# A change to a kernel

A Trainium2 kernel in raw Bass. Each change is traced through the code before it is run; then its result is given, and at the end why.

## The inputs

From the reference program:

~~~python
kernel_name = 'mk_rec_standalone_d1_rec_r8_31b990'
~~~

The reference program's inputs, by name, type and shape:

~~~text
r_numerical: float32 [512, 13]
r_cat_features: int32 [26, 512]
L0_rec_tables: float32 [26, 6250, 128]
L0_rec_w_wide: float32 [13, 1]
L0_rec_b_wide: float32 [1]
L0_rec_W1: float32 [3341, 256]
L0_rec_b1: float32 [256]
L0_rec_W2: float32 [256, 128]
L0_rec_b2: float32 [128]
L0_rec_W3: float32 [128, 1]
L0_rec_b3: float32 [1]
~~~

## The kernel

This version passes the check below.

~~~python
from contextlib import ExitStack
import concourse.bass as bass
from concourse import mybir
F32 = mybir.dt.float32
I32 = mybir.dt.int32
U8 = mybir.dt.uint8
ALU = mybir.AluOpType
ACT = mybir.ActivationFunctionType
P = 128
LATE_TABLES = (23, 24)
LATE = len(LATE_TABLES)
SLOTS = 6
BY_SYNC = [(0, 2), (0, 3)]
BY_SCALAR = [(0, 1)]
REGS = 32
ROWS_A_STEP = 4
PICK_TABLE = 12
PICK_RING = 6
PICK_PIECE = 4
W1_CUTS = [0, 2, 8, 17, 26]
def build(nc, num, cat, tables, w_wide, b_wide, W1, b1, W2, b2, W3, b3, out):
    B, NUM = num.shape
    T, V, D = tables.shape
    H1, H2 = W2.shape
    CH = B // P
    KH = H1 // P
    K0 = NUM + 1
    BODY = T - LATE
    TILES = LATE * CH
    ROW = D * 4
    PER = V // P
    REST = V - PER * P
    BLOCKS = PER + 1
    HALF = CH // 2
    HW = HALF * P
    PIECES = PER // PICK_PIECE + 1
    assert 0 < REST <= P and PER % PICK_PIECE == 0
    assert LATE == 2 and B == CH * P and D == P and H2 == P and KH == 2 and T * CH <= P and W1_CUTS[-1] == T
    assert all(t == 0 for t, c in BY_SYNC + BY_SCALAR)
    OTHERS = [t for t in range(1, T) if t not in LATE_TABLES and t != PICK_TABLE]
    PARTS = [(t, q) for t in OTHERS[:-4] for q in range(2)] + [(0, 0)]
    PARTS += [(t, q) for t in OTHERS[-4:-1] for q in range(2)] + [(0, 1)]
    PARTS += [(t, q) for t in OTHERS[-1:] for q in range(2)]
    LAST = len(PARTS)
    assert HALF == 2 and LAST == (BODY - 1) * 2 and PARTS[0][1] == 0 and PARTS[1][1] == 1
    PICK_PARTS = (2, LAST - 8)
    PICK_END = LAST - 7
    def tiles(i):
        t, q = PARTS[i]
        return [(t, q + 2 * j) for j in range(HALF)]
    def blocks(i):
        lo, hi = PICK_PARTS
        return range((i - lo) * BLOCKS // (hi - lo), (i + 1 - lo) * BLOCKS // (hi - lo)) if lo <= i < hi else range(0)
    def rows_apart(t, c):
        return (t, c) in BY_SYNC + BY_SCALAR
    BODY_TILES = [(0, 0)] + [tile for i in range(LAST) for tile in tiles(i) if tile != (0, 0) and not rows_apart(*tile)]
    assert BODY_TILES[1] == (1, 0)
    def part_of(t, c):
        return PARTS.index((t, c % 2))
    def by_pool(i):
        return sum(not rows_apart(t, c) for t, c in tiles(i))
    rows = tables.rearrange("t v d -> (t v) d")
    row_bytes = tables.bitcast(U8).rearrange("t v d -> t (v d)")
    ctx = ExitStack()
    with ctx:
        def sb(name, shape, dt=F32):
            return ctx.enter_context(nc.sbuf_tensor(name, shape, dt))
        def bank(name):
            return ctx.enter_context(nc.psum_tensor(name, [P, 512], F32))
        def sem(name):
            return ctx.enter_context(nc.semaphore(name))
        def chunk(c):
            return slice(c * P, (c + 1) * P)
        def late_turn(n):
            return turn[(LAST + n) % 2][:, 0:P]
        def first_half(k, q):
            return first_layer[k][q][:, 0:HW]
        def first_chunk(k, c):
            return first_layer[k][c % 2][:, chunk(c // 2)]
        def second_chunk(c):
            return first_layer[0][c % 2][:, HW + c // 2 * P:HW + (c // 2 + 1) * P]
        def total_of(c):
            return total[c % 2][:, 0:D]
        def by_halves(ap):
            return ap.rearrange("x (j q p) -> x q j p", j=HALF, q=2)
        def sum_chunk(c):
            return emb_sum[:, c % 2, chunk(c // 2)]
        first_cat = sb("first_cat", [P, 1], I32)
        next_cat = sb("next_cat", [P, 1], I32)
        next_lim = sb("next_lim", [P, 1])
        next_neg = sb("next_neg", [P, 1])
        next_sum = sb("next_sum", [P, 1])
        next_row = sb("next_row", [P, 1], I32)
        first_lim = sb("first_lim", [P, 1])
        first_neg = sb("first_neg", [P, 1])
        first_row = sb("first_row", [P, 1], I32)
        cat_sb = sb("cat_sb", [T * CH, P], I32)
        cat_lim = sb("cat_lim", [T * CH, P])
        cat_neg = sb("cat_neg", [T * CH, P])
        cat_row = sb("cat_row", [T * CH, P])
        cat_byte = sb("cat_byte", [T * CH, P], I32)
        base = sb("base", [P, T, CH], I32)
        row_idx = sb("row_idx", [P, T * CH], I32)
        ident = sb("ident", [P, P])
        w1 = sb("w1", [P, T, H1])
        w1_num = sb("w1_num", [NUM, H1])
        vec_rows = sb("vec_rows", [KH + 2, P])
        vec_cols = sb("vec_cols", [P, KH + 2])
        b1_col, b2_col, w3_col = vec_cols[:, 0:KH], vec_cols[:, KH:KH + 1], vec_cols[:, KH + 1:KH + 2]
        ones = sb("ones", [P, D])
        w3_wide = sb("w3_wide", [P, D])
        w_wide_sb = sb("w_wide_sb", [K0, 1])
        w2 = sb("w2", [P, KH, H2])
        b3_sb = sb("b3_sb", [P, 1])
        table_warm = sb("table_warm", [1, 1])
        num_sb = sb("num_sb", [P, CH, K0])
        num_t = sb("num_t", [K0, B])
        wide = sb("wide", [P, CH])
        emb = sb("emb", [P, T, CH, D])
        emb_t = sb("emb_t", [P, SLOTS, HW])
        emb_sum = sb("emb_sum", [P, 2, HW])
        late_t = sb("late_t", [P, TILES, P])
        h1 = sb("h1", [P, KH, B])
        h2 = sb("h2", [H2, B])
        y = sb("y", [P, CH, D])
        block_rows = sb("block_rows", [P, BLOCKS, D])
        pick_cat = sb("pick_cat", [P, B], I32)
        pick_lim = sb("pick_lim", [P, B])
        pick_neg = sb("pick_neg", [P, B])
        row_int = sb("row_int", [P, BLOCKS], I32)
        row_no = sb("row_no", [P, BLOCKS])
        hot = sb("hot", [P, PICK_RING, B])
        pick_t = sb("pick_t", [P, B])
        first_layer = [[bank(f"first_layer{k}_{q}") for q in range(2)] for k in range(KH)]
        turn = [bank(f"turn{i}") for i in range(2)]
        total = [bank(f"total{i}") for i in range(2)]
        idx_bank, num_bank = total
        pick_bank, pick_row = total
        wide_cols, vec_place = total[0][:, 0:CH], total[0][:, CH:CH + KH + 2]
        first_loaded = sem("first_loaded")
        next_loaded = sem("next_loaded")
        cat_loaded = sem("cat_loaded")
        num_loaded = sem("num_loaded")
        w1_num_loaded = sem("w1_num_loaded")
        small_loaded = sem("small_loaded")
        w1_loaded = [sem(f"w1_loaded{i}") for i in range(len(W1_CUTS) - 1)]
        ident_steps = sem("ident_steps")
        base_ready = sem("base_ready")
        ones_ready = sem("ones_ready")
        vecs_ready = sem("vecs_ready")
        w3_ready = sem("w3_ready")
        first_steps = sem("first_steps")
        next_steps = sem("next_steps")
        cat_steps = sem("cat_steps")
        index_turned = sem("index_turned")
        rows_ready = sem("rows_ready")
        bytes_ready = sem("bytes_ready")
        fetched = {tile: sem(f"fetched{tile[0]}_{tile[1]}") for tile in BY_SYNC + BY_SCALAR}
        pick_cat_loaded = sem("pick_cat_loaded")
        blocks_loaded = [sem(f"blocks_loaded{i}") for i in range(PIECES)]
        row_int_ready = sem("row_int_ready")
        row_no_ready = sem("row_no_ready")
        pick_steps = sem("pick_steps")
        hot_ready = sem("hot_ready")
        hot_used = sem("hot_used")
        pick_copied = sem("pick_copied")
        pick_added = sem("pick_added")
        num_turned = sem("num_turned")
        num_copied = sem("num_copied")
        wide_done = sem("wide_done")
        vecs_turned = sem("vecs_turned")
        wide_ready = sem("wide_ready")
        gathered = [sem(f"gathered{t}_{q}") for t, q in PARTS]
        turned = sem("turned")
        copied = sem("copied")
        added = sem("added")
        used = sem("used")
        late_gathered = [sem(f"late_gathered{n}") for n in range(TILES)]
        late_turned = sem("late_turned")
        late_copied = sem("late_copied")
        late_added = sem("late_added")
        h1_low_done = sem("h1_low_done")
        h1_high_done = sem("h1_high_done")
        h1_low_ready = sem("h1_low_ready")
        h1_high_ready = sem("h1_high_ready")
        h2_done = sem("h2_done")
        h2_ready = sem("h2_ready")
        final_done = sem("final_done")
        y_ready = sem("y_ready")
        stored = sem("stored")
        SMALL = 7
        def load_piece(eng, i):
            lo, hi = i * PICK_PIECE, (i + 1) * PICK_PIECE
            if hi <= PER:
                eng.dma_start(block_rows[:, lo:hi, :],
                              tables[PICK_TABLE, 0:PER * P, :].rearrange("(p j) d -> p j d", j=PER)[:, lo:hi, :]
                              ).then_inc(blocks_loaded[i], 16)
            else:
                eng.dma_start(block_rows[0:REST, PER, :], tables[PICK_TABLE, PER * P:V, :]).then_inc(blocks_loaded[i], 16)
        def load_places(eng, t, c, lo):
            regs = [eng.alloc_register(f"at{c}_{lo + i}") for i in range(REGS)]
            eng.load(regs, cat_byte[t * CH + c:t * CH + c + 1, lo:lo + REGS])
            return regs
        def fetch_row(eng, reg, t, c, b):
            at = eng.snap(reg, donate=True, min_val=0, max_val=(V - 1) * ROW)
            eng.dma_start(emb[b:b + 1, t, c, :].bitcast(U8), row_bytes[t:t + 1, bass.ds(at, ROW)]
                          ).then_inc(fetched[t, c], 16)
        block = ctx.enter_context(nc.Block(no_gpsimd_drain=True))
        @block.sync
        def _(sp):
            with nc.allow_non_contiguous_dma(reason="one index for each partition"):
                sp.dma_start(first_cat[:, :], cat[0:1, 0:P].rearrange("a p -> p a")).then_inc(first_loaded, 16)
                sp.dma_start(next_cat[:, :], cat[1:2, 0:P].rearrange("a p -> p a")).then_inc(next_loaded, 16)
            for i, loaded in enumerate(w1_loaded):
                lo, hi = W1_CUTS[i], W1_CUTS[i + 1]
                sp.dma_start(w1[:, lo:hi, :], W1[NUM + lo * D:NUM + hi * D, :].rearrange("(t d) n -> d t n", d=D)
                             ).then_inc(loaded, 16)
            sp.wait_ge(bytes_ready, 1)
            for t, c in BY_SYNC:
                for lo in range(0, P, REGS):
                    regs = load_places(sp, t, c, lo)
                    for i in range(REGS):
                        fetch_row(sp, regs[i], t, c, lo + i)
                    del regs
            for c in range(CH):
                sp.wait_ge(y_ready, c + 1)
                sp.dma_start(out[chunk(c), :], y[:, c, :]).then_inc(stored, 16)
            sp.wait_ge(stored, 16 * CH)
        @block.gpsimd
        def _(gp):
            nc.gpsimd.memset(ident[:, :], 0.0).then_inc(ident_steps, 1)
            gp.wait_ge(ident_steps, 1)
            nc.gpsimd.affine_select(out=ident[:, :], in_=ident[:, :], compare_op=ALU.not_equal, fill=1.0,
                                    base=0, pattern=[[-1, P]], channel_multiplier=1).then_inc(ident_steps, 1)
            nc.gpsimd.iota(base[:, :, :], pattern=[[V, T], [0, CH]], base=0,
                           channel_multiplier=0).then_inc(base_ready, 1)
            nc.gpsimd.iota(row_int[:, 0:PER], pattern=[[1, PER]], base=0, channel_multiplier=PER
                           ).then_inc(row_int_ready, 1)
            nc.gpsimd.iota(row_int[:, PER:BLOCKS], pattern=[[1, 1]], base=PER * P, channel_multiplier=1
                           ).then_inc(row_int_ready, 1)
            def gather(t, c, index, landed):
                nc.gpsimd.indirect_dma_start(emb[:, t, c, :], None, rows, bass.IndirectOffsetOnAxis(ap=index, axis=0)
                                             ).then_inc(landed, 16)
            def column(t, c):
                return row_idx[:, t * CH + c:t * CH + c + 1]
            gp.wait_ge(first_steps, 3)
            gather(0, 0, first_row[:, :], gathered[part_of(0, 0)])
            gp.wait_ge(next_steps, 4)
            gather(1, 0, next_row[:, :], gathered[part_of(1, 0)])
            gp.wait_ge(rows_ready, 1)
            for t, c in BODY_TILES[2:]:
                gather(t, c, column(t, c), gathered[part_of(t, c)])
            for n in range(TILES):
                c, g = divmod(n, LATE)
                gather(LATE_TABLES[g], c, column(LATE_TABLES[g], c), late_gathered[n])
        @block.tensor
        def _(pe):
            pe.wait_ge(ident_steps, 2)
            pe.wait_ge(cat_steps, 3)
            nc.tensor.transpose(idx_bank[:, 0:T * CH], cat_row[:, :],
                                ident[0:T * CH, 0:T * CH]).then_inc(index_turned, 1)
            pe.wait_ge(num_loaded, 16)
            pe.wait_ge(ones_ready, 1)
            for c in range(CH):
                mm = nc.tensor.transpose(num_bank[0:K0, chunk(c)], num_sb[:, c, :], ident[:, :])
            mm.then_inc(num_turned, 1)
            pe.wait_ge(num_copied, 1)
            pe.wait_ge(w1_num_loaded, 16)
            for q in range(2):
                cols = by_halves(num_t[0:NUM, :])[:, q, :, :]
                for k in range(KH):
                    nc.tensor.matmul(first_half(k, q), w1_num[:, chunk(k)], cols, start=True, stop=True)
            def turn_part(i):
                if by_pool(i):
                    pe.wait_ge(gathered[i], 16 * by_pool(i))
                if i >= 2:
                    pe.wait_ge(added, i - 1)
                for j, (t, c) in enumerate(tiles(i)):
                    if (t, c) in fetched:
                        pe.wait_ge(fetched[t, c], 16 * P)
                    mm = nc.tensor.transpose(turn[i % 2][:, chunk(j)], emb[:, t, c, :], ident[:, :])
                mm.then_inc(turned, 1)
            def wait_w1(t, seen=set()):
                part = max(i for i, lo in enumerate(W1_CUTS) if lo <= t)
                if part not in seen:
                    pe.wait_ge(w1_loaded[part], 16)
                    seen.add(part)
            def sum_part(i):
                t, q = PARTS[i]
                wait_w1(t)
                pe.wait_ge(copied, i + 1)
                for k in range(KH):
                    mm = nc.tensor.matmul(first_half(k, q), w1[:, t, chunk(k)], emb_t[:, i % SLOTS, :],
                                          start=False, stop=False, skip_group_check=True)
                mm.then_inc(used, 1)
            def pick_block(j):
                if j == 0:
                    pe.wait_ge(vecs_ready, 1)
                if j % PICK_PIECE == 0:
                    pe.wait_ge(blocks_loaded[j // PICK_PIECE], 16)
                pe.wait_ge(hot_ready, j + 1)
                n = P if j < PER else REST
                mm = nc.tensor.matmul(pick_bank[:, :], block_rows[0:n, j, :], hot[0:n, j % PICK_RING, :],
                                      start=(j == 0), stop=(j == PER))
                mm.then_inc(hot_used, 1)
            def sum_picked():
                pe.wait_ge(pick_copied, 1)
                wait_w1(PICK_TABLE)
                for q in range(2):
                    for k in range(KH):
                        nc.tensor.matmul(first_half(k, q), w1[:, PICK_TABLE, chunk(k)], by_halves(pick_t[:, :])[:, q, :, :],
                                         start=False, stop=False, skip_group_check=True)
            def small_products():
                pe.wait_ge(small_loaded, 16 * SMALL)
                for c in range(CH):
                    mm = nc.tensor.matmul(wide_cols[:, c:c + 1], num_t[:, chunk(c)], w_wide_sb[:, :],
                                          start=True, stop=True)
                mm.then_inc(wide_done, 1)
                nc.tensor.transpose(vec_place, vec_rows[:, :],
                                    ident[0:KH + 2, 0:KH + 2]).then_inc(vecs_turned, 1)
            turn_part(0)
            for i in range(LAST):
                if i + 1 < LAST:
                    turn_part(i + 1)
                for j in blocks(i):
                    pick_block(j)
                if i + 1 < LAST:
                    sum_part(i)
                if i == PICK_PARTS[0] - 1:
                    small_products()
                if i == PICK_END:
                    sum_picked()
            def turn_tile(n):
                c, g = divmod(n, LATE)
                pe.wait_ge(late_gathered[n], 16)
                if n < 2:
                    pe.wait_ge(added, LAST - 1 + n)
                else:
                    pe.wait_ge(late_added, n - 1)
                nc.tensor.transpose(late_turn(n), emb[:, LATE_TABLES[g], c, :], ident[:, :]
                                    ).then_inc(late_turned, 1)
            def sum_tile(n):
                c, g = divmod(n, LATE)
                pe.wait_ge(late_copied, n + 1)
                if c >= 2:
                    pe.wait_ge(h2_ready, c - 1)
                for k, done in enumerate([h1_low_done, h1_high_done]):
                    mm = nc.tensor.matmul(first_chunk(k, c), w1[:, LATE_TABLES[g], chunk(k)], late_t[:, n, :],
                                          start=False, stop=False, skip_group_check=True)
                    if g == LATE - 1:
                        mm.then_inc(done, 1)
            def begin_total(c):
                pe.wait_ge(late_added, (c + 1) * LATE)
                if c >= 2:
                    pe.wait_ge(y_ready, c - 1)
                nc.tensor.matmul(total_of(c), sum_chunk(c), ident[:, :], start=True, stop=False, skip_group_check=True)
            def layer2(c):
                for k, ready in enumerate([h1_low_ready, h1_high_ready]):
                    pe.wait_ge(ready, c + 1)
                    mm = nc.tensor.matmul(second_chunk(c), w2[:, k, :], h1[:, k, chunk(c)],
                                          start=False, stop=False, skip_group_check=True)
                mm.then_inc(h2_done, 1)
            def layer3(c):
                pe.wait_ge(h2_ready, c + 1)
                if c == 0:
                    pe.wait_ge(w3_ready, 1)
                nc.tensor.matmul(total_of(c), h2[:, chunk(c)], w3_wide[:, :],
                                 start=False, stop=True, skip_group_check=True).then_inc(final_done, 1)
            for c in range(CH):
                n = c * LATE
                turn_tile(n)
                if c == 0:
                    sum_part(LAST - 1)
                else:
                    sum_tile(n - 1)
                    begin_total(c - 1)
                if c >= 2:
                    layer3(c - 2)
                turn_tile(n + 1)
                sum_tile(n)
                if 1 <= c < CH - 1:
                    layer2(c - 1)
            sum_tile(TILES - 1)
            layer2(CH - 2)
            layer2(CH - 1)
            layer3(CH - 2)
            begin_total(CH - 1)
            layer3(CH - 1)
        @block.vector
        def _(dve):
            nc.vector.memset(num_sb[:, :, NUM:K0], 1.0).then_inc(ones_ready, 1)
            nc.vector.memset(ones[:, :], 1.0).then_inc(ones_ready, 1)
            dve.wait_ge(first_loaded, 16)
            nc.vector.tensor_scalar(first_lim[:, :], first_cat[:, :], float(-V), float(V - 1), ALU.max, ALU.min
                                    ).then_inc(first_steps, 1)
            nc.vector.tensor_scalar(first_neg[:, :], first_cat[:, :], 0.0, float(V), ALU.is_lt, ALU.mult
                                    ).then_inc(first_steps, 1)
            dve.wait_ge(first_steps, 2)
            nc.vector.tensor_tensor(first_row[:, :], first_neg[:, :], first_lim[:, :], ALU.add
                                    ).then_inc(first_steps, 1)
            dve.wait_ge(cat_loaded, 16)
            nc.vector.tensor_scalar(cat_lim[:, :], cat_sb[:, :], float(-V), float(V - 1), ALU.max, ALU.min
                                    ).then_inc(cat_steps, 1)
            nc.vector.tensor_scalar(cat_neg[:, :], cat_sb[:, :], 0.0, float(V), ALU.is_lt, ALU.mult
                                    ).then_inc(cat_steps, 1)
            dve.wait_ge(next_loaded, 16)
            nc.vector.tensor_scalar(next_lim[:, :], next_cat[:, :], float(-V), float(V - 1), ALU.max, ALU.min
                                    ).then_inc(next_steps, 1)
            nc.vector.tensor_scalar(next_neg[:, :], next_cat[:, :], 0.0, float(V), ALU.is_lt, ALU.mult
                                    ).then_inc(next_steps, 1)
            dve.wait_ge(cat_steps, 2)
            nc.vector.tensor_tensor(cat_row[:, :], cat_neg[:, :], cat_lim[:, :], ALU.add).then_inc(cat_steps, 1)
            dve.wait_ge(next_steps, 2)
            nc.vector.tensor_tensor(next_sum[:, :], next_neg[:, :], next_lim[:, :], ALU.add).then_inc(next_steps, 1)
            dve.wait_ge(next_steps, 3)
            nc.vector.tensor_scalar(next_row[:, :], next_sum[:, :], float(V), None, ALU.add).then_inc(next_steps, 1)
            dve.wait_ge(base_ready, 1)
            dve.wait_ge(index_turned, 1)
            nc.vector.tensor_tensor(row_idx[:, :], idx_bank[:, 0:T * CH], base[:, :, :].rearrange("p t c -> p (t c)"),
                                    ALU.add).then_inc(rows_ready, 1)
            nc.vector.tensor_scalar(cat_byte[:, :], cat_row[:, :], float(ROW), None, ALU.mult).then_inc(bytes_ready, 1)
            dve.wait_ge(num_turned, 1)
            nc.vector.tensor_copy(num_t[:, :], num_bank[0:K0, :]).then_inc(num_copied, 1)
            dve.wait_ge(row_int_ready, 2)
            nc.vector.tensor_copy(row_no[:, :], row_int[:, :]).then_inc(row_no_ready, 1)
            dve.wait_ge(pick_cat_loaded, 16)
            nc.vector.tensor_scalar(pick_lim[:, :], pick_cat[:, :], float(-V), float(V - 1), ALU.max, ALU.min
                                    ).then_inc(pick_steps, 1)
            dve.wait_ge(pick_steps, 1)
            nc.vector.tensor_scalar(pick_neg[:, :], pick_lim[:, :], 0.0, float(V), ALU.is_lt, ALU.mult
                                    ).then_inc(pick_steps, 1)
            dve.wait_ge(pick_steps, 2)
            nc.vector.tensor_tensor(pick_row[:, :], pick_neg[:, :], pick_lim[:, :], ALU.add).then_inc(pick_steps, 1)
            dve.wait_ge(pick_steps, 3)
            dve.wait_ge(row_no_ready, 1)
            def hot_block(j):
                if j >= PICK_RING:
                    dve.wait_ge(hot_used, j - PICK_RING + 1)
                nc.vector.tensor_scalar(hot[:, j % PICK_RING, :], pick_row[:, :], row_no[:, j:j + 1], None, ALU.is_equal
                                        ).then_inc(hot_ready, 1)
            def small_steps():
                dve.wait_ge(wide_done, 1)
                dve.wait_ge(vecs_turned, 1)
                dve.wait_ge(small_loaded, 16 * SMALL)
                nc.vector.tensor_scalar(wide[:, :], wide_cols, 0.0, b3_sb[:, 0:1], ALU.max, ALU.add
                                        ).then_inc(wide_ready, 1)
                nc.vector.tensor_copy(vec_cols[:, :], vec_place).then_inc(vecs_ready, 1)
                dve.wait_ge(vecs_ready, 1)
                dve.wait_ge(ones_ready, 2)
                nc.vector.tensor_scalar(w3_wide[:, :], ones[:, :], w3_col, None, ALU.mult).then_inc(w3_ready, 1)
            for j in blocks(PICK_PARTS[0]):
                hot_block(j)
            for i, (_, q) in enumerate(PARTS):
                dve.wait_ge(turned, i + 1)
                if i >= SLOTS:
                    dve.wait_ge(used, i - SLOTS + 1)
                nc.vector.tensor_copy(emb_t[:, i % SLOTS, :], turn[i % 2][:, 0:HW]).then_inc(copied, 1)
                if i < 2:
                    nc.vector.tensor_copy(emb_sum[:, q, :], turn[i][:, 0:HW]).then_inc(added, 1)
                else:
                    dve.wait_ge(added, i)
                    if i > PICK_END:
                        dve.wait_ge(pick_added, 2)
                    nc.vector.tensor_tensor(emb_sum[:, q, :], turn[i % 2][:, 0:HW], emb_sum[:, q, :], ALU.add
                                            ).then_inc(added, 1)
                if i == PICK_PARTS[0] - 1:
                    small_steps()
                if i >= PICK_PARTS[0]:
                    for j in blocks(i + 1):
                        hot_block(j)
                if i == PICK_PARTS[1] - 1:
                    dve.wait_ge(hot_used, BLOCKS)
                    nc.vector.tensor_copy(pick_t[:, :], pick_bank[:, :]).then_inc(pick_copied, 1)
                if i == PICK_END:
                    dve.wait_ge(added, i + 1)
                    for q in range(2):
                        sums = emb_sum[:, q, :].rearrange("d (j p) -> d j p", j=HALF)
                        nc.vector.tensor_tensor(sums, by_halves(pick_bank[:, :])[:, q, :, :], sums, ALU.add
                                                ).then_inc(pick_added, 1)
            def relu_h1_high(c):
                dve.wait_ge(h1_high_done, c + 1)
                nc.vector.tensor_scalar(h1[:, 1, chunk(c)], first_chunk(1, c), b1_col[:, 1:2], 0.0,
                                        ALU.add, ALU.max).then_inc(h1_high_ready, 1)
            def relu_h2(c):
                dve.wait_ge(h2_done, c + 1)
                nc.vector.tensor_scalar(h2[:, chunk(c)], second_chunk(c), b2_col, 0.0, ALU.add, ALU.max
                                        ).then_inc(h2_ready, 1)
            def add_tile(n):
                c, g = divmod(n, LATE)
                dve.wait_ge(late_copied, n + 1)
                if n == 0:
                    dve.wait_ge(added, LAST)
                else:
                    dve.wait_ge(late_added, n)
                nc.vector.tensor_tensor(sum_chunk(c), late_turn(n), sum_chunk(c), ALU.add).then_inc(late_added, 1)
            for c in range(CH):
                add_tile(c * LATE)
                if c >= 1:
                    relu_h1_high(c - 1)
                add_tile(c * LATE + 1)
                if 1 <= c < CH - 1:
                    relu_h2(c - 1)
            relu_h1_high(CH - 1)
            relu_h2(CH - 2)
            relu_h2(CH - 1)
        @block.scalar
        def _(act):
            act.dma_start(cat_sb[:, :], cat.rearrange("t (c p) -> (t c) p", p=P)).then_inc(cat_loaded, 16)
            act.wait_ge(ones_ready, 1)
            act.dma_start(num_sb[:, :, 0:NUM], num.rearrange("(c p) k -> p c k", p=P)).then_inc(num_loaded, 16)
            act.dma_start(w1_num[:, :], W1[0:NUM, :]).then_inc(w1_num_loaded, 16)
            act.dma_start(w_wide_sb[0:NUM, :], w_wide).then_inc(small_loaded, 16)
            act.dma_start(w_wide_sb[NUM:K0, :], b_wide.unsqueeze(0)).then_inc(small_loaded, 16)
            act.dma_start(b3_sb[:, :], b3.partition_broadcast(P)).then_inc(small_loaded, 16)
            act.dma_start(vec_rows[0:KH, :], b1.rearrange("(k p) -> k p", p=P)).then_inc(small_loaded, 16)
            act.dma_start(vec_rows[KH:KH + 1, :], b2.unsqueeze(0)).then_inc(small_loaded, 16)
            act.dma_start(vec_rows[KH + 1:KH + 2, :], W3.rearrange("p a -> a p")).then_inc(small_loaded, 16)
            act.dma_start(w2[:, :, :], W2.rearrange("(k p) n -> p k n", p=P)).then_inc(small_loaded, 16)
            act.dma_start(pick_cat[:, :], cat[PICK_TABLE, :].partition_broadcast(P)).then_inc(pick_cat_loaded, 16)
            act.wait_ge(ident_steps, 2)
            nc.scalar.activation(table_warm[:, :], ident[0:1, 0:1], ACT.Sigmoid)
            act.wait_ge(bytes_ready, 1)
            places = [(t, c, b) for t, c in BY_SCALAR for b in range(P)]
            regs = []
            for i in range(LAST):
                act.wait_ge(turned, i + 1)
                if i < PIECES:
                    load_piece(act, i)
                for t, c, b in places[i * ROWS_A_STEP:(i + 1) * ROWS_A_STEP]:
                    if b % REGS == 0:
                        regs = load_places(act, t, c, b)
                    fetch_row(act, regs.pop(0), t, c, b)
            def copy_tile(n):
                act.wait_ge(late_turned, n + 1)
                nc.scalar.copy(late_t[:, n, :], late_turn(n)).then_inc(late_copied, 1)
            def relu_h1_low(c):
                act.wait_ge(h1_low_done, c + 1)
                nc.scalar.activation(h1[:, 0, chunk(c)], first_chunk(0, c), ACT.Relu,
                                     bias=b1_col[:, 0:1]).then_inc(h1_low_ready, 1)
            def squash(c):
                act.wait_ge(final_done, c + 1)
                nc.scalar.activation(y[:, c, :], total_of(c), ACT.Sigmoid,
                                     bias=wide[:, c:c + 1]).then_inc(y_ready, 1)
            act.wait_ge(vecs_ready, 1)
            act.wait_ge(wide_ready, 1)
            for c in range(CH):
                copy_tile(c * LATE)
                if c >= 1:
                    relu_h1_low(c - 1)
                if c >= 2:
                    squash(c - 2)
                copy_tile(c * LATE + 1)
            relu_h1_low(CH - 1)
            squash(CH - 2)
            squash(CH - 1)
_NAMES = ["r_numerical", "r_cat_features", "L0_rec_tables", "L0_rec_w_wide", "L0_rec_b_wide", "L0_rec_W1",
          "L0_rec_b1", "L0_rec_W2", "L0_rec_b2", "L0_rec_W3", "L0_rec_b3"]
def kernel(**inputs):
    import numpy as np
    import concourse.bacc as bacc
    from concourse import mybir
    from concourse.bass_utils import run_bass_kernel_spmd
    nc = bacc.Bacc("TRN2", target_bir_lowering=False, num_devices=1)
    arrays, args = {}, []
    for name in _NAMES:
        a = np.ascontiguousarray(inputs[name])
        arrays[f"in_{name}"] = a
        args.append(nc.dram_tensor(f"in_{name}", a.shape, mybir.dt.from_np(a.dtype), kind="ExternalInput").ap())
    shape = (inputs["r_numerical"].shape[0], inputs["L0_rec_tables"].shape[2])
    args.append(nc.dram_tensor("out", shape, mybir.dt.float32, kind="ExternalOutput").ap())
    build(nc, *args)
    result = run_bass_kernel_spmd(nc, [arrays], core_ids=[0])
    return result.results[0]["out"]
~~~

## The check

Each version is built for the chip and then run in the instruction-level simulator with its race detector on. The run must end, and the outputs must be finite and agree with the reference within bounds. A version can fail by a data race, a semaphore race, a deadlock, NaN or inf, wrong values, a read of memory that it has not written, or a refusal by the build. The simulator fills memory that was never written with NaN and refuses most reads of bytes that still belong to an earlier tile.

## Change 1, to the kernel above

~~~diff
--- before.py
+++ after.py
@@ -80,7 +80,7 @@
         def second_chunk(c):
             return first_layer[0][c % 2][:, HW + c // 2 * P:HW + (c // 2 + 1) * P]
         def total_of(c):
-            return total[c % 2][:, 0:D]
+            return total[c % 2][:, c // 2 * D:(c // 2 + 1) * D]
         def by_halves(ap):
             return ap.rearrange("x (j q p) -> x q j p", j=HALF, q=2)
         def sum_chunk(c):
@@ -176,6 +176,7 @@
         added = sem("added")
         used = sem("used")
         late_gathered = [sem(f"late_gathered{n}") for n in range(TILES)]
+        totals_begun = sem("totals_begun")
         late_turned = sem("late_turned")
         late_copied = sem("late_copied")
         late_added = sem("late_added")
@@ -336,7 +337,7 @@
                 if n < 2:
                     pe.wait_ge(added, LAST - 1 + n)
                 else:
-                    pe.wait_ge(late_added, n - 1)
+                    pe.wait_ge(late_copied, n - 1)
                 nc.tensor.transpose(late_turn(n), emb[:, LATE_TABLES[g], c, :], ident[:, :]
                                     ).then_inc(late_turned, 1)
             def sum_tile(n):
@@ -350,10 +351,9 @@
                     if g == LATE - 1:
                         mm.then_inc(done, 1)
             def begin_total(c):
-                pe.wait_ge(late_added, (c + 1) * LATE)
-                if c >= 2:
-                    pe.wait_ge(y_ready, c - 1)
-                nc.tensor.matmul(total_of(c), sum_chunk(c), ident[:, :], start=True, stop=False, skip_group_check=True)
+                pe.wait_ge(added, LAST)
+                nc.tensor.matmul(total_of(c), sum_chunk(c), ident[:, :], start=(c < 2), stop=False, skip_group_check=True
+                                 ).then_inc(totals_begun, 1)
             def layer2(c):
                 for k, ready in enumerate([h1_low_ready, h1_high_ready]):
                     pe.wait_ge(ready, c + 1)
@@ -362,6 +362,7 @@
                 mm.then_inc(h2_done, 1)
             def layer3(c):
                 pe.wait_ge(h2_ready, c + 1)
+                pe.wait_ge(late_added, (c + 1) * LATE)
                 if c == 0:
                     pe.wait_ge(w3_ready, 1)
                 nc.tensor.matmul(total_of(c), h2[:, chunk(c)], w3_wide[:, :],
@@ -373,18 +374,26 @@
                     sum_part(LAST - 1)
                 else:
                     sum_tile(n - 1)
-                    begin_total(c - 1)
-                if c >= 2:
+                if c == 1:
+                    begin_total(2)
+                    begin_total(3)
+                if 2 <= c < CH - 1:
                     layer3(c - 2)
+                if c == CH - 1:
+                    sum_tile(n)
                 turn_tile(n + 1)
-                sum_tile(n)
+                if c == 0:
+                    begin_total(0)
+                    begin_total(1)
+                if c < CH - 1:
+                    sum_tile(n)
                 if 1 <= c < CH - 1:
                     layer2(c - 1)
+            layer3(CH - 3)
             sum_tile(TILES - 1)
             layer2(CH - 2)
             layer2(CH - 1)
             layer3(CH - 2)
-            begin_total(CH - 1)
             layer3(CH - 1)
         @block.vector
         def _(dve):
@@ -487,12 +496,12 @@
                                         ).then_inc(h2_ready, 1)
             def add_tile(n):
                 c, g = divmod(n, LATE)
-                dve.wait_ge(late_copied, n + 1)
-                if n == 0:
-                    dve.wait_ge(added, LAST)
-                else:
+                dve.wait_ge(totals_begun, c + 1)
+                dve.wait_ge(late_gathered[n], 16)
+                if n > 0:
                     dve.wait_ge(late_added, n)
-                nc.vector.tensor_tensor(sum_chunk(c), late_turn(n), sum_chunk(c), ALU.add).then_inc(late_added, 1)
+                nc.vector.tensor_tensor(total_of(c), total_of(c), emb[:, LATE_TABLES[g], c, :], ALU.add
+                                        ).then_inc(late_added, 1)
             for c in range(CH):
                 add_tile(c * LATE)
                 if c >= 1:
~~~

### Trace

1. The hunks, with CH = 4, HALF = 2, HW = 256, D = 128, T = 26, LAST = 46, TILES = 8.
- `total_of(c)`: chunks 0 and 2 now take columns 0:128 and 128:256 of `total[0]`; chunks 1 and 3 the same columns of `total[1]`.
- New semaphore `totals_begun`.
- `turn_tile`: for n ≥ 2 waits on `late_copied` instead of `late_added`; touches `turn[n % 2]`.
- `begin_total`: waits only on `added >= 46`, uses `start=(c < 2)`, increments `totals_begun`; the `y_ready` wait is removed.
- `layer3`: adds `late_added >= 2(c + 1)`.
- PE tail loop reordered; all four `begin_total` calls move to c = 0 and c = 1.
- `add_tile`: VectorE now reads and writes `total_of(c)` in PSUM, adds `emb` directly, and waits on `totals_begun` and `late_gathered[n]` instead of `late_copied` and `added`.

2. The new tail orders (T = turn_tile, S = sum_tile, B = begin_total, L2, L3).
PE: T0, sum_part(45), T1, B0, B1, S0 | T2, S1, B2, B3, T3, S2, L2(0) | T4, S3, L3(0), T5, S4, L2(1) | T6, S5, S6, T7 | L3(1), S7, L2(2), L2(3), L3(2), L3(3).
DVE: A0, A1, A2, high0, A3, h2(0), A4, high1, A5, h2(1), A6, high2, A7, high3, h2(2), h2(3).
ACT: copy0, copy1, copy2, low0, copy3, copy4, low1, sq0, copy5, copy6, low2, sq1, copy7, low3, sq2, sq3.

3. `turn_tile`. `late_turn(n)` now has one reader, `copy_tile`, because `add_tile` no longer reads it. T2 writes `turn[0]` after `late_copied >= 1`, which is copy0, the last reader of that bank. T7 waits for 6, which includes copy5. T0 and T1 keep `added >= 45` and `>= 46`. The turn banks stay ordered.

4. Bank `total[0]`, B2 against A0 and A1. A0 waits on `totals_begun >= 1` (B0) and `late_gathered[0]`; A1 waits on the same count, `late_gathered[1]` and `late_added >= 1`. Both read and write `total[0][:, 0:128]` on all 128 partitions. B2 is a TensorE write to `total[0][:, 128:256]`. Is B2 ordered after A1? Its own wait is `added >= 46`, met before A0 is issued. Apart from B1's own `added >= 46`, the PE waits between B0 and B2 are S0 `late_copied >= 1`, T2 `late_gathered[2]` and `late_copied >= 1`, and S1 `late_copied >= 2` (c = 0, so no `h2_ready`). These come from ScalarE and DMA, and `copy_tile` waits only on `late_turned`. No chain passes through `late_added`. In the other direction, A0 and A1 need only B0. B2 and A0/A1 are therefore unordered. The Trainium skill, "PSUM — Partial Sum Buffer", states that two engines on one bank and quadrant collide even at disjoint columns, and that guards go by bank and quadrant, not by address. This is a PSUM bank conflict, and the missing order holds on every schedule.

5. Bank `total[1]`, B3 against A2. A2 waits on `totals_begun >= 2`, which is B1, plus `late_gathered[2]` and `late_added >= 2`. It writes `total[1][:, 0:128]`. B3 writes `total[1][:, 128:256]` directly after B2 with no wait that involves VectorE. A3 comes after high0, which needs only `h1_high_done >= 1` from S1, issued before B2; so A3 is also unordered with B3. A second conflict of the same kind.

6. L3 and squash against later adds. L3(0) writes `total[0][:, 0:128]` after `h2_ready >= 1` and `late_added >= 2`. A4 follows h2(0) on VectorE, waits on `totals_begun >= 3` and `late_added >= 4`, and writes `total[0][:, 128:256]`. Nothing in A4 or A5 waits on `final_done` or `y_ready`. A5 follows high1, which needs S3, issued before L3(0). So L3(0) and sq0 (a ScalarE read of `total[0]`) are unordered with A4 and A5. The removed `y_ready >= c - 1` was the line that kept chunk c out of the bank until chunk c − 2 had been squashed. L3(1) and sq1 meet A7 in `total[1]` in the same way: L3(1) needs `late_added >= 4` only.

7. Written bits. B0 with `start=True` clears the bits of the whole `total[0]` bank on four quadrants and sets columns 0:128. B2 with `start=False` finds 128:256 clear, since no matmul into `total[0]` lies between, and overwrites. Matmuls run in program order on PE, so B0 precedes B2. VectorE writes leave the bits alone, so L3(0) and L3(2) add onto the VectorE-updated sums where the bits are set. B1 and B3 behave likewise. The accumulation is right in value.

8. Layout. B writes `sum_chunk(c).T`, batch on partitions and D on columns. `emb[:, t, c, :]` has batch on partitions too, shape [128, 128]. `add_tile` has one PSUM input, one SBUF input and an fp32 PSUM output, which VectorE allows. `emb` for tables 23 and 24 is written by the gathers that `late_gathered[n] >= 16` awaits.

9. Earlier users of the total banks. `pick_bank` is `total[0]`, last read by the `pick_added` adds at i = `PICK_END` = 39. Parts i > 39 wait on `pick_added >= 2`, and B0 waits on `added >= 46`, so that read is finished. `pick_row` in `total[1]` was last read by `hot_block`, which precedes `hot_used >= BLOCKS` on VectorE. `emb_sum` is complete at `added == 46` and no longer written afterwards.

10. First-layer banks under the reorder. S4 and S5 wait on `h2_ready >= 1`; S6 and S7 wait for 2. S6 now comes before L3(1) and needs h2(1), which needs L2(1), issued earlier. The waits inside `sum_tile` are unchanged and still guard `first_layer[k][c % 2]`.

11. Deadlock. A0 to A3 need B0 and B1; A4 to A7 need B2 and B3; all four need only `added`. L3(0) needs h2(0), behind A3, high0 and L2(0), all reachable. On ACT, sq0 needs L3(0), which PE issues before T5, and copy5 follows. T7 needs copy5. sq1 sits before copy7 and needs L3(1), issued after T7 and before S7, which needs copy7: L3(1) needs h2(1) and `late_added >= 4`, both met. low2 needs S5. L2(3) needs high3 after S7 and A7. Every wait can be reached.

12. Semaphores. `totals_begun` rises 1 to 4 from one engine in the order B0, B1, B2, B3, matching `c + 1`. `late_added` and `late_copied` each have one producer. Each threshold names one increment.

13. Weighing. Values, operands, counts and termination hold, and no two unordered accesses share bytes. The fault is by bank: chunks c and c + 2 now share a bank with no guard between engines. First met is B2's TensorE write into `total[0]` against A0/A1 on VectorE, then B3 against A2/A3, then L3(0) and sq0 against A4/A5. The missing order is certain on every schedule; the remaining doubt is only whether the detector reports at bank granularity. The forecast is a data race as a PSUM bank conflict.

Verdict before the run: it fails with a data race (chance of passing: 10 in 100).

### Result

The version failed with a data race.

~~~text
PsumBankConflict: PSUM bank conflict (core 0): PE WRITE(total0) and the earlier DVE WRITE(total0) both use PSUM bank 6, partitions 0-31, and nothing orders them: the earlier instruction is DVE instruction #167 and engine PE is only synchronized with DVE instructions through #166.
Prior Instruction I-1563 : DVE TensorTensor wait:S[late_gathered0]>=16 out=[dt.float32@total0_set:[[512, 128], [1, 128]]] in=[dt.float32@total0_set:[[512, 128], [1, 128]], dt.float32@emb_set+11776:[[13312, 128], [1, 128]]] op=AluOpType.add  update:S[late_added]++1
Current Instruction I-1122 :  PE Matmult wait:S[added]>=46 out=[dt.float32@total0_set+128:[[512, 128], [1, 128]]] in=[dt.float32@ident_set:[[128, 128], [1, 128]], dt.float32@emb_sum_set+128:[[512, 128], [1, 128]]] start_tensor_calc=False stop_tensor_calc=False tile_size=(128, 128) tile_position=(0, 0)  update:S[totals_begun]++1
~~~

## Trying a fix

Step 4 found it: the PE write at `total0_set+128` is B2, and DVE #167, gated by `late_gathered0`, is A0, both in bank 6. Steps 5 and 6 name the sibling conflicts. All begins must precede the adds, and later adds must follow the squash of chunk c − 2.

~~~diff
--- before.py
+++ after.py
@@ -375,7 +375,4 @@
                 else:
                     sum_tile(n - 1)
-                if c == 1:
-                    begin_total(2)
-                    begin_total(3)
                 if 2 <= c < CH - 1:
                     layer3(c - 2)
@@ -386,4 +383,6 @@
                     begin_total(0)
                     begin_total(1)
+                    begin_total(2)
+                    begin_total(3)
                 if c < CH - 1:
                     sum_tile(n)
@@ -497,5 +496,7 @@
             def add_tile(n):
                 c, g = divmod(n, LATE)
-                dve.wait_ge(totals_begun, c + 1)
+                dve.wait_ge(totals_begun, CH)
+                if c >= 2:
+                    dve.wait_ge(y_ready, c - 1)
                 dve.wait_ge(late_gathered[n], 16)
                 if n > 0:
~~~

`totals_begun >= 4` puts B0 to B3 before every add, and `y_ready >= c - 1` puts L3(0), sq0 before A4 and L3(1), sq1 before A6. L3(2) and L3(3) inherit that order through `late_added`. The risk is a cycle: sq0 needs h2(0), issued before A4; sq1 needs h2(1), issued before A6, and neither L3(1) nor S6 needs A6. Copy7 follows sq1 and T7. No cycle appears, so a pass is likely. Chance of passing: 90 in 100.

The patched version passed the check.

The pass bears out both halves together: all four begins before any add, and chunk c's adds behind the squash of chunk c − 2; neither half was run alone, nor the patched version on a chip. The patch cures the fault and keeps the change. It also holds chunk 0's adds behind B3, which the rule does not ask: by the code, a threshold of 3 would do for chunk 0, since B3 writes the other bank.

## Why change 1 failed

The deciding rule is in the Trainium skill, "PSUM — Partial Sum Buffer": two engines on one bank and quadrant collide even at disjoint columns. On a chip an overlap raises `PSUM_COLLISION` and mostly drops the VectorE write, so the harm is real whenever the two coincide (not run).

Before the change VectorE added into SBUF `sum_chunk(c)`, and `begin_total` waited on `late_added` and `y_ready`.

The trace in hindsight. The forecast was right, and step 4 decided it. Step 5 is wrong that B3 has "no wait that involves VectorE": it has its own `added >= 46`, which is already met and orders none of the late adds, so the conflict stands. Step 6 is wrong that L3(1) needs `late_added >= 4` "only": it also waits on `h2_ready >= 2`. That h2(1) comes before A6 on VectorE, so A6 as well as A7 is unordered with L3(1) and sq1. The result settles step 13's doubt: the detector reports by bank and quadrant. The conflicts of steps 5 and 6 were not run to a report; the patched version covers step 5 by `totals_begun >= 4` with all four begins at c = 0, and step 6 by the `y_ready` wait.

To carry over. When a change packs two chunks into disjoint columns of one PSUM bank, list every TensorE, VectorE and ScalarE access to that bank and find a semaphore chain for each cross-engine pair that shares a 32-partition quadrant of it. A wait for one chunk's count does not by itself order its bank neighbour's later access: `totals_begun >= 1` covered B0, not B2.
